# Paired index broadcasts copied from PSUM to SBUF by the Scalar engine, with PSUM banks reassigned and the matmul/interaction schedule re-interleaved

A Trainium2 kernel in raw Bass, reviewed for correctness before it was run.

## The reference

~~~python
import numpy as np
import jax
import jax.numpy as jnp
def _softmax(x, axis=-1):
    return jax.nn.softmax(x, axis=axis)
def _gelu(x):
    return jax.nn.gelu(x, approximate=True)
def _silu(x):
    return jax.nn.silu(x)
def _sigmoid(x):
    return jax.nn.sigmoid(x)
def _layernorm(x, axis=-1, eps=1e-05):
    m = jnp.mean(x, axis=axis, keepdims=True)
    v = jnp.var(x, axis=axis, keepdims=True)
    return (x - m) / jnp.sqrt(v + eps)
def _scatter_add(tgt, idx, src, axis=0):
    return tgt.at[idx].add(src)
def _segment_sum(src, seg, n):
    return jax.ops.segment_sum(src, seg, n)
kernel_name = 'mk_dlrm_tower_d1_rec_r8_3e0854'
def setup_inputs(seed: int=0):
    np.random.seed(seed)
    _w = jnp.asarray
    def _rec_inputs():
        import jax
        import jax.numpy as jnp
        _tk = jax.random.key(seed)
        dense_ctx = jax.random.normal(jax.random.fold_in(_tk, 190), (2048, 16), jnp.float32)
        ids = jnp.stack([jax.random.randint(jax.random.fold_in(_tk, 200 + f), (2048,), 0, v, jnp.int32) for f, v in enumerate([1250, 12500, 125000, 1250, 1000, 1250, 12500, 12500, 12500, 1250, 1250, 1250, 1000, 12500, 12500, 1250, 1000, 1250, 12500, 1000, 12500, 1250, 1000, 1250, 1250, 1000, 1250])], axis=1)
        tbl_0 = 0.05 * jax.random.normal(jax.random.fold_in(_tk, 500 + 0), (1250, 128), jnp.float32)
        tbl_1 = 0.05 * jax.random.normal(jax.random.fold_in(_tk, 500 + 1), (12500, 128), jnp.float32)
        tbl_2 = 0.05 * jax.random.normal(jax.random.fold_in(_tk, 500 + 2), (125000, 128), jnp.float32)
        tbl_3 = 0.05 * jax.random.normal(jax.random.fold_in(_tk, 500 + 3), (1250, 128), jnp.float32)
        tbl_4 = 0.05 * jax.random.normal(jax.random.fold_in(_tk, 500 + 4), (1000, 128), jnp.float32)
        tbl_5 = 0.05 * jax.random.normal(jax.random.fold_in(_tk, 500 + 5), (1250, 128), jnp.float32)
        tbl_6 = 0.05 * jax.random.normal(jax.random.fold_in(_tk, 500 + 6), (12500, 128), jnp.float32)
        tbl_7 = 0.05 * jax.random.normal(jax.random.fold_in(_tk, 500 + 7), (12500, 128), jnp.float32)
        tbl_8 = 0.05 * jax.random.normal(jax.random.fold_in(_tk, 500 + 8), (12500, 128), jnp.float32)
        tbl_9 = 0.05 * jax.random.normal(jax.random.fold_in(_tk, 500 + 9), (1250, 128), jnp.float32)
        tbl_10 = 0.05 * jax.random.normal(jax.random.fold_in(_tk, 500 + 10), (1250, 128), jnp.float32)
        tbl_11 = 0.05 * jax.random.normal(jax.random.fold_in(_tk, 500 + 11), (1250, 128), jnp.float32)
        tbl_12 = 0.05 * jax.random.normal(jax.random.fold_in(_tk, 500 + 12), (1000, 128), jnp.float32)
        tbl_13 = 0.05 * jax.random.normal(jax.random.fold_in(_tk, 500 + 13), (12500, 128), jnp.float32)
        tbl_14 = 0.05 * jax.random.normal(jax.random.fold_in(_tk, 500 + 14), (12500, 128), jnp.float32)
        tbl_15 = 0.05 * jax.random.normal(jax.random.fold_in(_tk, 500 + 15), (1250, 128), jnp.float32)
        tbl_16 = 0.05 * jax.random.normal(jax.random.fold_in(_tk, 500 + 16), (1000, 128), jnp.float32)
        tbl_17 = 0.05 * jax.random.normal(jax.random.fold_in(_tk, 500 + 17), (1250, 128), jnp.float32)
        tbl_18 = 0.05 * jax.random.normal(jax.random.fold_in(_tk, 500 + 18), (12500, 128), jnp.float32)
        tbl_19 = 0.05 * jax.random.normal(jax.random.fold_in(_tk, 500 + 19), (1000, 128), jnp.float32)
        tbl_20 = 0.05 * jax.random.normal(jax.random.fold_in(_tk, 500 + 20), (12500, 128), jnp.float32)
        tbl_21 = 0.05 * jax.random.normal(jax.random.fold_in(_tk, 500 + 21), (1250, 128), jnp.float32)
        tbl_22 = 0.05 * jax.random.normal(jax.random.fold_in(_tk, 500 + 22), (1000, 128), jnp.float32)
        tbl_23 = 0.05 * jax.random.normal(jax.random.fold_in(_tk, 500 + 23), (1250, 128), jnp.float32)
        tbl_24 = 0.05 * jax.random.normal(jax.random.fold_in(_tk, 500 + 24), (1250, 128), jnp.float32)
        tbl_25 = 0.05 * jax.random.normal(jax.random.fold_in(_tk, 500 + 25), (1000, 128), jnp.float32)
        tbl_26 = 0.05 * jax.random.normal(jax.random.fold_in(_tk, 500 + 26), (1250, 128), jnp.float32)
        _rk = jax.random.fold_in(_tk, 7)
        W_top1 = 0.0521996 * jax.random.normal(jax.random.fold_in(_tk, 801), (367, 512), jnp.float32)
        W_top2 = 0.0441942 * jax.random.normal(jax.random.fold_in(_tk, 802), (512, 256), jnp.float32)
        W_top3 = 0.0625 * jax.random.normal(jax.random.fold_in(_tk, 803), (256, 1), jnp.float32)
        b_top1 = jnp.zeros((512,), jnp.float32)
        b_top2 = jnp.zeros((256,), jnp.float32)
        return (dense_ctx, ids, tbl_0, tbl_1, tbl_2, tbl_3, tbl_4, tbl_5, tbl_6, tbl_7, tbl_8, tbl_9, tbl_10, tbl_11, tbl_12, tbl_13, tbl_14, tbl_15, tbl_16, tbl_17, tbl_18, tbl_19, tbl_20, tbl_21, tbl_22, tbl_23, tbl_24, tbl_25, tbl_26, W_top1, b_top1, W_top2, b_top2, W_top3)
    dense_ctx, ids, tbl_0, tbl_1, tbl_2, tbl_3, tbl_4, tbl_5, tbl_6, tbl_7, tbl_8, tbl_9, tbl_10, tbl_11, tbl_12, tbl_13, tbl_14, tbl_15, tbl_16, tbl_17, tbl_18, tbl_19, tbl_20, tbl_21, tbl_22, tbl_23, tbl_24, tbl_25, tbl_26, W_top1, b_top1, W_top2, b_top2, W_top3 = _rec_inputs()
    def _L0_rec_setup():
        import jax, jax.numpy as jnp
        import numpy as np
        NUM_FEATURES = 27
        EMBED_DIM = 128
        BATCH = 4096
        key = jax.random.key(seed)
        inputs = jax.random.normal(key, (BATCH, NUM_FEATURES, EMBED_DIM), dtype=jnp.float32)
        return {'inputs': inputs}
    _L0_rec_all = _L0_rec_setup()
    _L0_rec_in = {k: v for k, v in _L0_rec_all.items() if k in ()}
    del _L0_rec_all
    return {'dense_ctx': dense_ctx, 'ids': ids, 'tbl_0': tbl_0, 'tbl_1': tbl_1, 'tbl_2': tbl_2, 'tbl_3': tbl_3, 'tbl_4': tbl_4, 'tbl_5': tbl_5, 'tbl_6': tbl_6, 'tbl_7': tbl_7, 'tbl_8': tbl_8, 'tbl_9': tbl_9, 'tbl_10': tbl_10, 'tbl_11': tbl_11, 'tbl_12': tbl_12, 'tbl_13': tbl_13, 'tbl_14': tbl_14, 'tbl_15': tbl_15, 'tbl_16': tbl_16, 'tbl_17': tbl_17, 'tbl_18': tbl_18, 'tbl_19': tbl_19, 'tbl_20': tbl_20, 'tbl_21': tbl_21, 'tbl_22': tbl_22, 'tbl_23': tbl_23, 'tbl_24': tbl_24, 'tbl_25': tbl_25, 'tbl_26': tbl_26, 'W_top1': W_top1, 'b_top1': b_top1, 'W_top2': W_top2, 'b_top2': b_top2, 'W_top3': W_top3}
def reference(dense_ctx, ids, tbl_0, tbl_1, tbl_2, tbl_3, tbl_4, tbl_5, tbl_6, tbl_7, tbl_8, tbl_9, tbl_10, tbl_11, tbl_12, tbl_13, tbl_14, tbl_15, tbl_16, tbl_17, tbl_18, tbl_19, tbl_20, tbl_21, tbl_22, tbl_23, tbl_24, tbl_25, tbl_26, W_top1, b_top1, W_top2, b_top2, W_top3):
    import jax
    import jax.numpy as jnp
    def _L0_rec_ref(inputs):
        import jax, jax.numpy as jnp
        import numpy as np
        NUM_FEATURES = 27
        EMBED_DIM = 128
        BATCH = 4096
        interactions = jnp.einsum('bnd,bmd->bnm', inputs, inputs)
        n = inputs.shape[1]
        i, j = jnp.triu_indices(n, k=1)
        return interactions[:, i, j]
    e = jnp.stack([tbl_0[ids[:, 0]], tbl_1[ids[:, 1]], tbl_2[ids[:, 2]], tbl_3[ids[:, 3]], tbl_4[ids[:, 4]], tbl_5[ids[:, 5]], tbl_6[ids[:, 6]], tbl_7[ids[:, 7]], tbl_8[ids[:, 8]], tbl_9[ids[:, 9]], tbl_10[ids[:, 10]], tbl_11[ids[:, 11]], tbl_12[ids[:, 12]], tbl_13[ids[:, 13]], tbl_14[ids[:, 14]], tbl_15[ids[:, 15]], tbl_16[ids[:, 16]], tbl_17[ids[:, 17]], tbl_18[ids[:, 18]], tbl_19[ids[:, 19]], tbl_20[ids[:, 20]], tbl_21[ids[:, 21]], tbl_22[ids[:, 22]], tbl_23[ids[:, 23]], tbl_24[ids[:, 24]], tbl_25[ids[:, 25]], tbl_26[ids[:, 26]]], axis=1)
    z = _L0_rec_ref(e)
    z = z.reshape(z.shape[0], -1)
    h = jnp.concatenate([z, dense_ctx], axis=1)
    h = jnp.maximum(h @ W_top1 + b_top1, 0.0)
    h = jnp.maximum(h @ W_top2 + b_top2, 0.0)
    y = h @ W_top3
    return y
_drawn_inputs = setup_inputs
def setup_inputs(seed=0):
    import zlib
    import numpy as np
    out = dict(_drawn_inputs(seed))
    spreads = {'b_top1': (0.0, 0.1), 'b_top2': (0.0, 0.1)}
    factors = {}
    for name, (base, spread) in spreads.items():
        noise = np.random.default_rng([zlib.crc32(name.encode()), seed]).standard_normal(out[name].shape)
        drawn = base * np.exp(spread * noise) if base else spread * noise
        out[name] = jnp.asarray(drawn.astype(out[name].dtype))
    for name, factor in factors.items():
        out[name] = (out[name] * factor).astype(out[name].dtype)
    return out
~~~

## The kernel before

This version failed with a data race:

~~~text
PsumBankConflict: PSUM bank conflict (core 0): DVE READ(psR) and the earlier PE WRITE(psR) both use PSUM bank 6, partitions 0-31, and nothing orders them: the earlier instruction is PE instruction #18 and engine DVE is only synchronized with PE instructions through #17. Two engines may not access one 2048-byte PSUM bank within the same 32-partition quadrant at the same time, reads included and whether or not their bytes overlap (here partitions 0-124 on PE and 0-124 on DVE): the bank is one single-ported RAM per partition and the hardware does not arbitrate. On trn2 the NEFF runs to completion and NRT reports TRAINIUM_NC_ERROR_TYPE_PSUM_COLLISION (NRT_EXEC_COMPLETED_WITH_ERR, code 1004), a colliding read can return corrupted data and a colliding Activation or DVE write is mostly dropped; measured for every pairing of a PE write, an Activation read or write and a DVE read or write in one block, clean across quadrants and across banks. Order the two with a semaphore wait, or put them on different banks. (neuron-cc's scheduler fences such pairs, in a pass concourse does not run; Tile serializes the accesses to each PSUM bank.)
Prior Instruction I-580 :  PE Matmult out=[dt.float32@psR_set+256:[[512, 125], [1, 256]]] in=[dt.float32r@idsT_set:[[2048, 27], [1, 256]], dt.float32r@select_set+125:[[1000, 27], [1, 125]]] start_tensor_calc=True stop_tensor_calc=True tile_size=(32, 128) tile_position=(0, 0)  update:S[r_done]++1
[cut]
~~~

~~~python
from contextlib import ExitStack
import concourse.bass as bass
from concourse import mybir
ALU = mybir.AluOpType
ACT = mybir.ActivationFunctionType
F32 = mybir.dt.float32
F32R = mybir.dt.float32r
I32 = mybir.dt.int32
P = 128
DMA = 16
SPLIT_ROWS = 125
ONEHOT = (4, 12, 16, 19, 22, 24, 25, 26)
GATHERED = ((0, 1, 4), (5, 1, 4), (9, 1, 3), (13, 1, 3), (17, 3, 3), (18, 3, 2))
def spread(few, many):
    steps, taken = [], 0
    for n, step in enumerate(few):
        steps.append(step)
        upto = len(many) * (n + 1) // len(few)
        steps += many[taken:upto]
        taken = upto
    return steps
def dlrm_tower(nc, dense_ctx, ids, tables, W1, b1, W2, b2, W3, out):
    batch, F = ids.shape
    D = tables[0].shape[1]
    ND = dense_ctx.shape[1]
    H1, H2 = W1.shape[1], W2.shape[1]
    TILES = batch // P
    UT = 2
    UNITS = TILES // UT
    UB = UT * P
    GROUP = 4
    QP = P // GROUP
    PAIRS = F * (F - 1) // 2
    K1 = -(-(PAIRS + ND) // P)
    C1, C2 = H1 // P, H2 // P
    assert D == P and F <= QP and PAIRS + ND == W1.shape[0] and TILES % UT == 0
    TG = [[f0 + step * n for n in range(count)] for f0, step, count in GATHERED]
    NT = len(TG)
    TH = NT // 2
    assert NT % 2 == 0 and sorted(sum(TG, []) + list(ONEHOT)) == list(range(F))
    slot_of = {f: n for n, f in enumerate(sum(TG, []))}
    NF = len(slot_of)
    NO = len(ONEHOT)
    VR = SPLIT_ROWS
    chunks = [tables[f].shape[0] // VR for f in ONEHOT]
    first_chunk = [sum(chunks[:n]) for n in range(NO)]
    CMAX = max(chunks)
    kinds = sorted(set(chunks))
    assert all(tables[f].shape[0] % VR == 0 for f in ONEHOT) and NO % 2 == 0
    SG = 4
    NS = P // GROUP // SG
    VQ, AQ = (0,), (1, 2, 3)
    segments = []
    row = 0
    for i in range(F - 1):
        j = i + 1
        while j < F:
            n = min(F - j, P - row % P)
            segments.append((i, j, n, row // P, row % P))
            row, j = row + n, j + n
    dense_row = (row // P, row % P)
    assert row == PAIRS and row % P + ND <= P
    ZD = DMA * (len(segments) + 1)
    MS = C1 + C2 + 1
    RELUS = C1 + C2
    WEIGHT_DMAS = K1 + 4
    g_steps = [("G", s) for s in range(NS)]
    o_steps = [("O", k) for k in range(NO)]
    t_steps = [("T", q) for q in range(NT)]
    m_steps = [("M", m) for m in range(MS)]
    PHASE_A = spread(t_steps, spread(o_steps[:NS // 2], g_steps) + o_steps[NS // 2:])
    PHASE_B = spread(t_steps, g_steps + m_steps)
    with ExitStack() as ctx:
        def sb(name, shape, dt=F32):
            return ctx.enter_context(nc.sbuf_tensor(name, shape, dt))
        def bank(name):
            return ctx.enter_context(nc.psum_tensor(name, [P, 4, P], F32))
        def sem(name):
            return ctx.enter_context(nc.semaphore(name))
        ids_sb = sb("ids_sb", [P, TILES, F], I32)
        idx = sb("idx", [P, UT, F], I32)
        rows = sb("rows", [P, TILES, QP + ND])
        idsT = sb("idsT", [F, TILES, P], F32R)
        wide = sb("wide", [P, TILES * P])
        denseT = wide[0:ND, :].rearrange("d (t p) -> d t p", t=TILES)
        y_sb = wide[QP:QP + 1, :].rearrange("o (p t) -> o p t", t=TILES)
        W1_sb = sb("W1_sb", [P, K1, H1])
        W2_sb = sb("W2_sb", [P, C1, H2])
        W3_sb = sb("W3_sb", [P, C2])
        b1_sb = sb("b1_sb", [P, C1])
        b2_sb = sb("b2_sb", [P, C2])
        ident = sb("ident", [P, P])
        select = sb("select", [F, NO, VR], F32R)
        number = [sb(f"number{c}", [VR, c], I32) for c in kinds]
        numberf = [sb(f"numberf{c}", [VR, c]) for c in kinds]
        high = sb("high", [VR, sum(chunks), D], F32R)
        low = sb("low", [VR, sum(chunks), D], F32R)
        onehot = [sb(f"onehot{n}", [VR, CMAX, UB], F32R) for n in range(2)]
        E = [sb(f"E{u}", [P, NF, D]) for u in range(UT)]
        ET = sb("ET", [P, UT, P, QP])
        Gs_all = sb("Gs_all", [P, F, P])
        Gs = [Gs_all[P // UT * u:P // UT * u + F, :, :] for u in range(UT)]
        raw = [Gs_all[0:VR, n * F // 2:n * F // 2 + CMAX, :] for n in range(2)]
        Z = sb("Z", [P, K1, UB])
        h1 = sb("h1", [P, C1, UB])
        h2 = sb("h2", [P, C2, UB])
        psT = [bank(f"psT{n}") for n in range(2)]
        psG = [bank(f"psG{n}") for n in range(2)]
        psM = [bank(f"psM{n}") for n in range(2)]
        psR = bank("psR")
        psO = bank("psO")
        def flat(b):
            return b[:, :, :].rearrange("p a b -> p (a b)")
        def half(b, n):
            return flat(b)[:, n * UB:(n + 1) * UB]
        ids_landed = sem("ids_landed")
        dense_landed = sem("dense_landed")
        weights_landed = sem("weights_landed")
        cleared = sem("cleared")
        ident_ready = sem("ident_ready")
        numbers_made = sem("numbers_made")
        rows_ready = sem("rows_ready")
        select_ready = sem("select_ready")
        raw_landed = [sem(f"raw_landed{n}") for n in range(2)]
        high_ready = sem("high_ready")
        low_ready = sem("low_ready")
        idx_ready = sem("idx_ready")
        gathered = [[sem(f"gathered{u}_{q}") for q in range(NT)] for u in range(UT)]
        slot_free = sem("slot_free")
        rows_t_done = sem("rows_t_done")
        rows_t_dve = sem("rows_t_dve")
        rows_t_act = sem("rows_t_act")
        t_done = sem("t_done")
        et_dve = sem("et_dve")
        et_act = sem("et_act")
        r_done = sem("r_done")
        onehot_ready = sem("onehot_ready")
        o_done = sem("o_done")
        o_copied = sem("o_copied")
        g_done = sem("g_done")
        gs_dve = sem("gs_dve")
        gs_act = sem("gs_act")
        z_landed = [sem(f"z_landed{u}") for u in range(UT)]
        m_done = sem("m_done")
        relu_done = sem("relu_done")
        y_ready = sem("y_ready")
        out_landed = sem("out_landed")
        block = ctx.enter_context(nc.Block())
        def wait_since(eng, semaphore, count):
            if not (isinstance(count, int) and count <= 0):
                eng.wait_ge(semaphore, count)
        row_banks = [psT[0], psT[1], psM[0], psM[1]]
        RG = TILES // 4
        assert RG == len(row_banks)
        def weight_rows(c):
            return min(P, W1.shape[0] - c * P)
        @block.sync
        def _(sp):
            sp.dma_start(ids_sb[:], ids.rearrange("(p t) f -> p t f", t=TILES)).then_inc(ids_landed, DMA)
            def load_table(k):
                c = chunks[k]
                sp.dma_start(raw[k % 2][:, 0:c, :], tables[ONEHOT[k]].rearrange("(p c) d -> p c d", c=c))\
                  .then_inc(raw_landed[k % 2], DMA)
            load_table(0)
            sp.dma_start(rows[:, :, QP:], dense_ctx.rearrange("(p t) f -> p t f", t=TILES)).then_inc(dense_landed, DMA)
            load_table(1)
            for k in range(2, NO):
                sp.wait_ge(low_ready, k - 1)
                load_table(k)
            for c in range(K1):
                n = weight_rows(c)
                sp.dma_start(W1_sb[0:n, c, :], W1[c * P:c * P + n, :]).then_inc(weights_landed, DMA)
            sp.dma_start(W2_sb[:], W2.rearrange("(c p) n -> p c n", p=P)).then_inc(weights_landed, DMA)
            with nc.allow_non_contiguous_dma("vectors, once"):
                sp.dma_start(W3_sb[:], W3.rearrange("(c p) n -> p (c n)", p=P)).then_inc(weights_landed, DMA)
                sp.dma_start(b1_sb[:], b1.rearrange("(c p) -> p c", p=P)).then_inc(weights_landed, DMA)
                sp.dma_start(b2_sb[:], b2.rearrange("(c p) -> p c", p=P)).then_inc(weights_landed, DMA)
            sp.wait_ge(rows_t_act, RG)
            def scatter_tile(i, u, first):
                t = UT * i + u
                sp.wait_ge(gs_dve, NS * t + NS)
                sp.wait_ge(gs_act, NS * t + NS)
                if not first:
                    sp.wait_ge(m_done, MS * (i - 1) + C1)
                for fi, j, n, c, r in segments:
                    sp.dma_start(Z[r:r + n, c, u * P:(u + 1) * P], Gs[u][fi:fi + 1, j:j + n, :])\
                      .then_inc(z_landed[u], DMA)
                c, r = dense_row
                sp.dma_start(Z[r:r + ND, c, u * P:(u + 1) * P], denseT[:, bass.ts(t, 1), :])\
                  .then_inc(z_landed[u], DMA)
            for u in range(UT):
                scatter_tile(0, u, True)
            with sp.Fori(1, UNITS) as i:
                for u in range(UT):
                    scatter_tile(i, u, False)
            sp.wait_ge(y_ready, UNITS)
            sp.dma_start(out.rearrange("b o -> o b"), y_sb.rearrange("o p t -> o (p t)")).then_inc(out_landed, DMA)
            sp.wait_ge(out_landed, DMA)
        @block.gpsimd
        def _(pool):
            def gather_tile(i, u, first):
                t = UT * i + u
                pool.wait_ge(idx_ready, t + 1)
                pool.sem_inc(slot_free, 1)
                for q, group in enumerate(TG):
                    if not first:
                        pool.wait_ge(t_done, NT * (t - UT) + q + 1)
                        pool.sem_inc(slot_free, 1)
                    for f in group:
                        pool.indirect_dma_start(
                            E[u][:, slot_of[f], :], None, tables[f],
                            bass.IndirectOffsetOnAxis(ap=idx[:, u, f:f + 1], axis=0),
                        ).then_inc(gathered[u][q], DMA)
            pool.memset(ident[:], 0.0).then_inc(cleared, 1)
            pool.wait_ge(cleared, 1)
            pool.affine_select(out=ident[:], in_=ident[:], compare_op=ALU.not_equal, fill=1.0, base=0,
                               pattern=[[-1, P]], channel_multiplier=1).then_inc(ident_ready, 1)
            for n, c in enumerate(kinds):
                pool.iota(number[n][:], pattern=[[1, c]], base=0, channel_multiplier=c).then_inc(numbers_made, 1)
            for u in range(UT):
                gather_tile(0, u, True)
            with pool.Fori(1, UNITS) as i:
                for u in range(UT):
                    gather_tile(i, u, False)
        @block.tensor
        def _(pe):
            pe.wait_ge(ident_ready, 1)
            pe.wait_ge(rows_ready, 1)
            pe.wait_ge(dense_landed, DMA)
            for g in range(RG):
                for n in range(4):
                    last = pe.transpose(row_banks[g][0:QP + ND, n, :], rows[:, 4 * g + n, :], ident[:])
                last.then_inc(rows_t_done, 1)
            def T(i, u, q, first):
                t = UT * i + u
                pe.wait_ge(gathered[u][q], DMA * len(TG[q]) * (i + 1))
                if q >= 2 or not first:
                    pe.wait_ge(et_act if q % 2 else et_dve, TH * t + q // 2)
                else:
                    pe.wait_ge(rows_t_dve, RG)
                    pe.wait_ge(rows_t_act, RG)
                for n, f in enumerate(TG[q]):
                    last = pe.transpose(psT[q % 2][:, n, :], E[u][:, slot_of[f], :], ident[:])
                last.then_inc(t_done, 1)
            def R(i, k):
                pe.matmul(half(psR, k % 2)[0:VR, :], select[:, k, :], idsT[:, bass.ts(i, UT), :],
                          start=True, stop=True).then_inc(r_done, 1)
            def O(i, k, first, last_unit):
                n = NO * i + k
                pe.wait_ge(onehot_ready, n + 1)
                if not (first and k < 2):
                    pe.wait_ge(o_copied, n - 1)
                for c in range(chunks[k]):
                    for part in (high, low):
                        last = pe.matmul(half(psO, k % 2), part[:, first_chunk[k] + c, :], onehot[k % 2][:, c, :],
                                         start=(c == 0 and part is high), stop=(c == chunks[k] - 1 and part is low))
                last.then_inc(o_done, 1)
                if k + 2 < NO:
                    R(i, k + 2)
                elif not last_unit:
                    R(i + 1, k + 2 - NO)
            def G(i, u, s, first):
                t = UT * i + u
                if s == 0:
                    pe.wait_ge(et_dve, TH * t + TH)
                    pe.wait_ge(et_act, TH * t + TH)
                    pe.wait_ge(o_copied, NO * i + NO)
                if not (first and s < 2):
                    pe.wait_ge(gs_dve, NS * t + s - 1)
                    pe.wait_ge(gs_act, NS * t + s - 1)
                for m in range(SG):
                    b = GROUP * (s * SG + m)
                    stationary = ET[:, u, b:b + GROUP, :].rearrange("d b f -> d (b f)")
                    moving = ET[:, u, b:b + GROUP, 0:F]
                    last = pe.matmul(flat(psG[s % 2])[:, m * GROUP * F:(m + 1) * GROUP * F],
                                     stationary, moving, start=True, stop=True)
                last.then_inc(g_done, 1)
            def M(i, m):
                if m == 0:
                    for u in range(UT):
                        pe.wait_ge(z_landed[u], ZD * i + ZD)
                    wait_since(pe, y_ready, i)
                    wait_since(pe, relu_done, RELUS * i)
                elif m == C1:
                    pe.wait_ge(relu_done, RELUS * i + C1)
                elif m == C1 + C2:
                    pe.wait_ge(relu_done, RELUS * i + RELUS)
                elif m >= 2:
                    pe.wait_ge(relu_done, RELUS * i + m - 1)
                if m < C1:
                    for c in range(K1):
                        n = weight_rows(c)
                        last = pe.matmul(half(psM[m % 2], 0), W1_sb[0:n, c, m * P:(m + 1) * P], Z[0:n, c, :],
                                         start=(c == 0), stop=(c == K1 - 1))
                elif m < C1 + C2:
                    for c in range(C1):
                        last = pe.matmul(half(psM[m % 2], 0), W2_sb[:, c, (m - C1) * P:(m - C1 + 1) * P], h1[:, c, :],
                                         start=(c == 0), stop=(c == C1 - 1))
                else:
                    for c in range(C2):
                        last = pe.matmul(half(psM[0], 0)[0:1, :], W3_sb[:, c:c + 1], h2[:, c, :],
                                         start=(c == 0), stop=(c == C2 - 1))
                last.then_inc(m_done, 1)
            pe.wait_ge(rows_t_dve, RG)
            pe.wait_ge(select_ready, 1)
            R(0, 0)
            R(0, 1)
            def unit(i, first=False, last_unit=False):
                for step, n in PHASE_A:
                    if step == "T":
                        T(i, 0, n, first)
                    elif step == "O":
                        O(i, n, first, last_unit)
                    elif not first:
                        G(i - 1, 1, n, False)
                for step, n in PHASE_B:
                    if step == "T":
                        T(i, 1, n, False)
                    elif step == "G":
                        G(i, 0, n, first)
                    elif not first:
                        M(i - 1, n)
            unit(0, first=True)
            pe.wait_ge(weights_landed, DMA * WEIGHT_DMAS)
            unit(1)
            with pe.Fori(2, UNITS - 1) as i:
                unit(i)
            unit(UNITS - 1, last_unit=True)
            for s in range(NS):
                G(UNITS - 1, 1, s, False)
            for m in range(MS):
                M(UNITS - 1, m)
        def copy_et(eng, copy, i, u, q, first, done):
            t = UT * i + u
            f0, step, count = GATHERED[q]
            eng.wait_ge(t_done, NT * t + q + 1)
            if not first:
                eng.wait_ge(g_done, NS * (t - UT) + NS)
            dst = ET[:, u, :, f0:f0 + step * (count - 1) + 1:step].rearrange("d p f -> d f p")
            copy(dst, psT[q % 2][:, 0:count, :]).then_inc(done, 1)
        def copy_gs(eng, copy, i, u, s, quarters, done):
            t = UT * i + u
            if s == 0:
                wait_since(eng, z_landed[u], ZD * i)
            eng.wait_ge(g_done, NS * t + s + 1)
            for g in quarters:
                src = flat(psG[s % 2])[QP * g:QP * g + F, 0:SG * GROUP * F]\
                    .rearrange("i (n c) -> i n c", c=GROUP * F)[:, :, g * F:(g + 1) * F]
                dst = Gs[u][:, :, s * SG * GROUP:(s + 1) * SG * GROUP]\
                    .rearrange("i j (n c) -> i n j c", c=GROUP)[:, :, :, g]
                last = copy(dst, src)
            last.then_inc(done, 1)
        @block.vector
        def _(dve):
            dve.memset(rows[:, :, F:QP], 0.0)
            dve.wait_ge(ids_landed, DMA)
            for u in range(UT):
                dve.tensor_copy(idx[:, u, :], ids_sb[:, u, :]).then_inc(idx_ready, 1)
            dve.tensor_copy(rows[:, :, 0:F], ids_sb[:]).then_inc(rows_ready, 1)
            dve.memset(ET[:, :, :, F:], 0.0)
            dve.wait_ge(ident_ready, 1)
            for k, f in enumerate(ONEHOT):
                last = dve.tensor_copy(select[:, k, :], ident[0:F, f:f + 1].to_broadcast([F, VR]))
            last.then_inc(select_ready, 1)
            dve.wait_ge(numbers_made, len(kinds))
            for n in range(len(kinds)):
                last = dve.tensor_copy(numberf[n][:], number[n][:])
            last.then_inc(numbers_made, 1)
            for g in range(RG):
                dve.wait_ge(rows_t_done, g + 1)
                dve.tensor_copy(idsT[:, 4 * g:4 * g + 4, :], row_banks[g][0:F, :, :]).then_inc(rows_t_dve, 1)
            def split_low(k):
                c0, c = first_chunk[k], chunks[k]
                dve.wait_ge(high_ready, k + 1)
                dve.tensor_tensor(low[:, c0:c0 + c, :], raw[k % 2][:, 0:c, :],
                                  high[:, c0:c0 + c, :].bitcast(F32), ALU.subtract).then_inc(low_ready, 1)
            def H(i, k, first=False):
                n = NO * i + k
                dve.wait_ge(r_done, n + 1)
                if not first:
                    dve.wait_ge(o_done, n - 1)
                for c in range(chunks[k]):
                    last = dve.tensor_scalar(onehot[k % 2][:, c, :], half(psR, k % 2)[0:VR, :],
                                             numberf[kinds.index(chunks[k])][:, c:c + 1], None, ALU.is_equal)
                last.then_inc(onehot_ready, 1)
            dve.wait_ge(numbers_made, len(kinds) + 1)
            for k in range(2):
                split_low(k)
                H(0, k, True)
            def unit(i, first=False, last_unit=False):
                for step, n in PHASE_A:
                    if step == "T" and n % 2 == 0:
                        copy_et(dve, dve.tensor_copy, i, 0, n, first, et_dve)
                        if n == NT - 2:
                            next_indices(i, 0, last_unit)
                    elif step == "O":
                        if first and n + 2 < NO:
                            split_low(n + 2)
                        if n + 2 < NO:
                            H(i, n + 2)
                        elif not last_unit:
                            H(i + 1, n + 2 - NO)
                    elif step == "G" and not first:
                        copy_gs(dve, dve.tensor_copy, i - 1, 1, n, VQ, gs_dve)
                for step, n in PHASE_B:
                    if step == "T" and n % 2 == 0:
                        copy_et(dve, dve.tensor_copy, i, 1, n, first, et_dve)
                        if n == NT - 2:
                            next_indices(i, 1, last_unit)
                    elif step == "G":
                        copy_gs(dve, dve.tensor_copy, i, 0, n, VQ, gs_dve)
                    elif step == "M" and n == MS - 1 and not first:
                        write_y(i - 1)
            def next_indices(i, u, last_unit):
                if not last_unit:
                    dve.wait_ge(t_done, NT * (UT * i + u) + NT)
                    dve.tensor_copy(idx[:, u:u + 1, :], ids_sb[:, bass.ts(UT * (i + 1) + u, 1), :])\
                       .then_inc(idx_ready, 1)
            def write_y(i):
                dve.wait_ge(m_done, MS * i + MS)
                dve.tensor_copy(y_sb[:, :, bass.ds(UT * i, UT)].rearrange("o p t -> o t p"),
                                half(psM[0], 0)[0:1, :].rearrange("o (t p) -> o t p", t=UT)).then_inc(y_ready, 1)
            unit(0, first=True)
            unit(1)
            with dve.Fori(2, UNITS - 1) as i:
                unit(i)
            unit(UNITS - 1, last_unit=True)
            for s in range(NS):
                copy_gs(dve, dve.tensor_copy, UNITS - 1, 1, s, VQ, gs_dve)
            write_y(UNITS - 1)
        @block.scalar
        def _(act):
            def split_high(k):
                c0, c = first_chunk[k], chunks[k]
                act.wait_ge(raw_landed[k % 2], DMA * (k // 2 + 1))
                act.copy(high[:, c0:c0 + c, :], raw[k % 2][:, 0:c, :]).then_inc(high_ready, 1)
            def copy_o(i, k, first):
                n = NO * i + k
                act.wait_ge(o_done, n + 1)
                if not first:
                    act.wait_ge(g_done, NS * UT * i)
                act.copy(ET[:, :, :, ONEHOT[k]], half(psO, k % 2).rearrange("d (u p) -> d u p", u=UT))\
                   .then_inc(o_copied, 1)
            def relu(i, m):
                act.wait_ge(m_done, MS * i + m + 1)
                h, n, b = (h1, m, b1_sb) if m < C1 else (h2, m - C1, b2_sb)
                act.activation(h[:, n, :], half(psM[m % 2], 0), ACT.Relu, bias=b[:, n:n + 1]).then_inc(relu_done, 1)
            split_high(0)
            for g in range(RG):
                act.wait_ge(rows_t_done, g + 1)
                act.copy(denseT[:, 4 * g:4 * g + 4, :], row_banks[g][QP:QP + ND, :, :]).then_inc(rows_t_act, 1)
            split_high(1)
            def unit(i, first=False):
                for step, n in PHASE_A:
                    if step == "T" and n % 2:
                        copy_et(act, act.copy, i, 0, n, first, et_act)
                    elif step == "O":
                        if first and n + 2 < NO:
                            split_high(n + 2)
                        copy_o(i, n, first)
                    elif step == "G" and not first:
                        copy_gs(act, act.copy, i - 1, 1, n, AQ, gs_act)
                for step, n in PHASE_B:
                    if step == "T" and n % 2:
                        copy_et(act, act.copy, i, 1, n, first, et_act)
                    elif step == "G":
                        copy_gs(act, act.copy, i, 0, n, AQ, gs_act)
                    elif step == "M" and n < RELUS and not first:
                        relu(i - 1, n)
            unit(0, first=True)
            act.wait_ge(weights_landed, DMA * WEIGHT_DMAS)
            unit(1)
            with act.Fori(2, UNITS) as i:
                unit(i)
            for s in range(NS):
                copy_gs(act, act.copy, UNITS - 1, 1, s, AQ, gs_act)
            for m in range(RELUS):
                relu(UNITS - 1, m)
def kernel(**inputs):
    import numpy as np
    import concourse.bacc as bacc
    from concourse.bass_utils import run_bass_kernel_spmd
    nc = bacc.Bacc("TRN2", target_bir_lowering=False, num_devices=1)
    arrays, aps = {}, {}
    for name, value in inputs.items():
        arrays[f"in_{name}"] = np.ascontiguousarray(value)
        a = arrays[f"in_{name}"]
        aps[name] = nc.dram_tensor(f"in_{name}", a.shape, mybir.dt.from_np(a.dtype), kind="ExternalInput").ap()
    batch, features = inputs["ids"].shape
    out = nc.dram_tensor("y_out", (batch, 1), F32, kind="ExternalOutput").ap()
    dlrm_tower(nc, aps["dense_ctx"], aps["ids"], [aps[f"tbl_{f}"] for f in range(features)],
               aps["W_top1"], aps["b_top1"], aps["W_top2"], aps["b_top2"], aps["W_top3"], out)
    result = run_bass_kernel_spmd(nc, [arrays], core_ids=[0])
    return result.results[0]["y_out"]
~~~

## The change

The broadcast of the ids, which the one-hot comparison needs on 125 partitions, is now made two features at a time into the one bank `psR`. ScalarE evacuates that bank to a double-buffered SBUF tile `index`, so VectorE compares from SBUF and never touches `psR`. The tower matmuls shrink to a single bank `psM`, which frees a bank so that `psO` can be split in two. Phase B now alternates G and M steps, so each relu can finish behind an interaction group.

~~~diff
--- before.py
+++ after.py
@@ -45,9 +45,10 @@
     chunks = [tables[f].shape[0] // VR for f in ONEHOT]
     first_chunk = [sum(chunks[:n]) for n in range(NO)]
     CMAX = max(chunks)
     kinds = sorted(set(chunks))
-    assert all(tables[f].shape[0] % VR == 0 for f in ONEHOT) and NO % 2 == 0
+    RP = NO // 2
+    assert all(tables[f].shape[0] % VR == 0 for f in ONEHOT) and NO % 4 == 0
     SG = 4
     NS = P // GROUP // SG
     VQ, AQ = (0,), (1, 2, 3)
     segments = []
@@ -68,9 +69,10 @@
     o_steps = [("O", k) for k in range(NO)]
     t_steps = [("T", q) for q in range(NT)]
     m_steps = [("M", m) for m in range(MS)]
     PHASE_A = spread(t_steps, spread(o_steps[:NS // 2], g_steps) + o_steps[NS // 2:])
-    PHASE_B = spread(t_steps, g_steps + m_steps)
+    PHASE_B = spread(t_steps, [g_steps[0]] + [step for n in range(MS) for step in (m_steps[n], g_steps[n + 1])])
+    assert MS + 1 == NS
     with ExitStack() as ctx:
         def sb(name, shape, dt=F32):
             return ctx.enter_context(nc.sbuf_tensor(name, shape, dt))
         def bank(name):
@@ -94,8 +96,9 @@
         number = [sb(f"number{c}", [VR, c], I32) for c in kinds]
         numberf = [sb(f"numberf{c}", [VR, c]) for c in kinds]
         high = sb("high", [VR, sum(chunks), D], F32R)
         low = sb("low", [VR, sum(chunks), D], F32R)
+        index = sb("index", [VR, 2, 2, UB])
         onehot = [sb(f"onehot{n}", [VR, CMAX, UB], F32R) for n in range(2)]
         E = [sb(f"E{u}", [P, NF, D]) for u in range(UT)]
         ET = sb("ET", [P, UT, P, QP])
         Gs_all = sb("Gs_all", [P, F, P])
@@ -105,11 +108,11 @@
         h1 = sb("h1", [P, C1, UB])
         h2 = sb("h2", [P, C2, UB])
         psT = [bank(f"psT{n}") for n in range(2)]
         psG = [bank(f"psG{n}") for n in range(2)]
-        psM = [bank(f"psM{n}") for n in range(2)]
+        psM = bank("psM")
         psR = bank("psR")
-        psO = bank("psO")
+        psO = [bank(f"psO{n}") for n in range(2)]
         def flat(b):
             return b[:, :, :].rearrange("p a b -> p (a b)")
         def half(b, n):
             return flat(b)[:, n * UB:(n + 1) * UB]
@@ -133,8 +136,9 @@
         t_done = sem("t_done")
         et_dve = sem("et_dve")
         et_act = sem("et_act")
         r_done = sem("r_done")
+        index_ready = sem("index_ready")
         onehot_ready = sem("onehot_ready")
         o_done = sem("o_done")
         o_copied = sem("o_copied")
         g_done = sem("g_done")
@@ -148,9 +152,9 @@
         block = ctx.enter_context(nc.Block())
         def wait_since(eng, semaphore, count):
             if not (isinstance(count, int) and count <= 0):
                 eng.wait_ge(semaphore, count)
-        row_banks = [psT[0], psT[1], psM[0], psM[1]]
+        row_banks = [psT[0], psT[1], psG[0], psG[1]]
         RG = TILES // 4
         assert RG == len(row_banks)
         def weight_rows(c):
             return min(P, W1.shape[0] - c * P)
@@ -241,25 +245,31 @@
                     pe.wait_ge(rows_t_act, RG)
                 for n, f in enumerate(TG[q]):
                     last = pe.transpose(psT[q % 2][:, n, :], E[u][:, slot_of[f], :], ident[:])
                 last.then_inc(t_done, 1)
-            def R(i, k):
-                pe.matmul(half(psR, k % 2)[0:VR, :], select[:, k, :], idsT[:, bass.ts(i, UT), :],
-                          start=True, stop=True).then_inc(r_done, 1)
+            def R(i, r):
+                for n in range(2):
+                    last = pe.matmul(half(psR, n)[0:VR, :], select[:, 2 * r + n, :], idsT[:, bass.ts(i, UT), :],
+                                     start=True, stop=True)
+                last.then_inc(r_done, 1)
             def O(i, k, first, last_unit):
                 n = NO * i + k
                 pe.wait_ge(onehot_ready, n + 1)
                 if not (first and k < 2):
                     pe.wait_ge(o_copied, n - 1)
+                if k % 2:
+                    pe.wait_ge(index_ready, RP * i + k // 2 + 2)
                 for c in range(chunks[k]):
                     for part in (high, low):
-                        last = pe.matmul(half(psO, k % 2), part[:, first_chunk[k] + c, :], onehot[k % 2][:, c, :],
+                        last = pe.matmul(half(psO[k % 2], 0), part[:, first_chunk[k] + c, :], onehot[k % 2][:, c, :],
                                          start=(c == 0 and part is high), stop=(c == chunks[k] - 1 and part is low))
                 last.then_inc(o_done, 1)
-                if k + 2 < NO:
-                    R(i, k + 2)
-                elif not last_unit:
-                    R(i + 1, k + 2 - NO)
+                if k % 2:
+                    r = k // 2 + 2
+                    if r < RP:
+                        R(i, r)
+                    elif not last_unit:
+                        R(i + 1, r - RP)
             def G(i, u, s, first):
                 t = UT * i + u
                 if s == 0:
                     pe.wait_ge(et_dve, TH * t + TH)
@@ -279,32 +289,28 @@
                 if m == 0:
                     for u in range(UT):
                         pe.wait_ge(z_landed[u], ZD * i + ZD)
                     wait_since(pe, y_ready, i)
-                    wait_since(pe, relu_done, RELUS * i)
-                elif m == C1:
-                    pe.wait_ge(relu_done, RELUS * i + C1)
-                elif m == C1 + C2:
-                    pe.wait_ge(relu_done, RELUS * i + RELUS)
-                elif m >= 2:
-                    pe.wait_ge(relu_done, RELUS * i + m - 1)
+                else:
+                    pe.wait_ge(relu_done, RELUS * i + m)
                 if m < C1:
                     for c in range(K1):
                         n = weight_rows(c)
-                        last = pe.matmul(half(psM[m % 2], 0), W1_sb[0:n, c, m * P:(m + 1) * P], Z[0:n, c, :],
+                        last = pe.matmul(half(psM, 0), W1_sb[0:n, c, m * P:(m + 1) * P], Z[0:n, c, :],
                                          start=(c == 0), stop=(c == K1 - 1))
                 elif m < C1 + C2:
                     for c in range(C1):
-                        last = pe.matmul(half(psM[m % 2], 0), W2_sb[:, c, (m - C1) * P:(m - C1 + 1) * P], h1[:, c, :],
+                        last = pe.matmul(half(psM, 0), W2_sb[:, c, (m - C1) * P:(m - C1 + 1) * P], h1[:, c, :],
                                          start=(c == 0), stop=(c == C1 - 1))
                 else:
                     for c in range(C2):
-                        last = pe.matmul(half(psM[0], 0)[0:1, :], W3_sb[:, c:c + 1], h2[:, c, :],
+                        last = pe.matmul(half(psM, 0)[0:1, :], W3_sb[:, c:c + 1], h2[:, c, :],
                                          start=(c == 0), stop=(c == C2 - 1))
                 last.then_inc(m_done, 1)
             pe.wait_ge(rows_t_dve, RG)
             pe.wait_ge(select_ready, 1)
             R(0, 0)
+            pe.wait_ge(index_ready, 1)
             R(0, 1)
             def unit(i, first=False, last_unit=False):
                 for step, n in PHASE_A:
                     if step == "T":
@@ -375,13 +381,13 @@
                 dve.tensor_tensor(low[:, c0:c0 + c, :], raw[k % 2][:, 0:c, :],
                                   high[:, c0:c0 + c, :].bitcast(F32), ALU.subtract).then_inc(low_ready, 1)
             def H(i, k, first=False):
                 n = NO * i + k
-                dve.wait_ge(r_done, n + 1)
+                dve.wait_ge(index_ready, RP * i + k // 2 + 1)
                 if not first:
                     dve.wait_ge(o_done, n - 1)
                 for c in range(chunks[k]):
-                    last = dve.tensor_scalar(onehot[k % 2][:, c, :], half(psR, k % 2)[0:VR, :],
+                    last = dve.tensor_scalar(onehot[k % 2][:, c, :], index[:, k // 2 % 2, k % 2, :],
                                              numberf[kinds.index(chunks[k])][:, c:c + 1], None, ALU.is_equal)
                 last.then_inc(onehot_ready, 1)
             dve.wait_ge(numbers_made, len(kinds) + 1)
             for k in range(2):
@@ -418,9 +424,9 @@
                        .then_inc(idx_ready, 1)
             def write_y(i):
                 dve.wait_ge(m_done, MS * i + MS)
                 dve.tensor_copy(y_sb[:, :, bass.ds(UT * i, UT)].rearrange("o p t -> o t p"),
-                                half(psM[0], 0)[0:1, :].rearrange("o (t p) -> o t p", t=UT)).then_inc(y_ready, 1)
+                                half(psM, 0)[0:1, :].rearrange("o (t p) -> o t p", t=UT)).then_inc(y_ready, 1)
             unit(0, first=True)
             unit(1)
             with dve.Fori(2, UNITS - 1) as i:
                 unit(i)
@@ -438,27 +444,41 @@
                 n = NO * i + k
                 act.wait_ge(o_done, n + 1)
                 if not first:
                     act.wait_ge(g_done, NS * UT * i)
-                act.copy(ET[:, :, :, ONEHOT[k]], half(psO, k % 2).rearrange("d (u p) -> d u p", u=UT))\
+                act.copy(ET[:, :, :, ONEHOT[k]], half(psO[k % 2], 0).rearrange("d (u p) -> d u p", u=UT))\
                    .then_inc(o_copied, 1)
+            def copy_index(i, r, first=False):
+                n = RP * i + r
+                act.wait_ge(r_done, n + 1)
+                if not first:
+                    act.wait_ge(onehot_ready, 2 * n - 2)
+                act.copy(index[:, r % 2, :, :], flat(psR)[0:VR, :].rearrange("v (n b) -> v n b", n=2))\
+                   .then_inc(index_ready, 1)
             def relu(i, m):
                 act.wait_ge(m_done, MS * i + m + 1)
                 h, n, b = (h1, m, b1_sb) if m < C1 else (h2, m - C1, b2_sb)
-                act.activation(h[:, n, :], half(psM[m % 2], 0), ACT.Relu, bias=b[:, n:n + 1]).then_inc(relu_done, 1)
+                act.activation(h[:, n, :], half(psM, 0), ACT.Relu, bias=b[:, n:n + 1]).then_inc(relu_done, 1)
             split_high(0)
             for g in range(RG):
                 act.wait_ge(rows_t_done, g + 1)
                 act.copy(denseT[:, 4 * g:4 * g + 4, :], row_banks[g][QP:QP + ND, :, :]).then_inc(rows_t_act, 1)
             split_high(1)
-            def unit(i, first=False):
+            copy_index(0, 0, True)
+            copy_index(0, 1, True)
+            def unit(i, first=False, last_unit=False):
                 for step, n in PHASE_A:
                     if step == "T" and n % 2:
                         copy_et(act, act.copy, i, 0, n, first, et_act)
                     elif step == "O":
                         if first and n + 2 < NO:
                             split_high(n + 2)
                         copy_o(i, n, first)
+                        r = n // 2 + 2
+                        if n % 2 and r < RP:
+                            copy_index(i, r)
+                        elif n % 2 and not last_unit:
+                            copy_index(i + 1, r - RP)
                     elif step == "G" and not first:
                         copy_gs(act, act.copy, i - 1, 1, n, AQ, gs_act)
                 for step, n in PHASE_B:
                     if step == "T" and n % 2:
@@ -469,10 +489,11 @@
                         relu(i - 1, n)
             unit(0, first=True)
             act.wait_ge(weights_landed, DMA * WEIGHT_DMAS)
             unit(1)
-            with act.Fori(2, UNITS) as i:
+            with act.Fori(2, UNITS - 1) as i:
                 unit(i)
+            unit(UNITS - 1, last_unit=True)
             for s in range(NS):
                 copy_gs(act, act.copy, UNITS - 1, 1, s, AQ, gs_act)
             for m in range(RELUS):
                 relu(UNITS - 1, m)
~~~

## The check

The check is the build for the chip, then a run in the instruction-level simulator with its race detector on. The run must end, and the outputs must be finite and agree with the reference within bounds. The ways it can end:

A. it passes
B. a data race: two accesses to the same memory (SBUF, PSUM or DRAM) that nothing orders, a PSUM bank conflict among them
C. a semaphore race: a wait that different increments can meet, or an increment or clear that is not ordered with a wait and can change what the wait sees
D. deadlock or hang: instructions wait on each other for ever, whether the build finds the cycle, the simulator stops, or the run times out
E. NaN or inf turns up in an output or on the way
F. wrong values: finite, but they differ from the reference by more than the check allows
G. a read of memory that was never written or still holds another tile's data, or an access out of bounds
H. the build refuses the kernel: no space, an operand or instruction that the hardware rules do not allow, or a check of the builder such as low-precision accumulation
I. the chip stops the program with an error

## The review, before the run

Constants: UNITS=8, UT=2, NO=8, RP=4, NS=8, MS=7, RELUS=6, NT=6, TH=3, chunks 8 or 10.

**The old fault, `psR`.** PE writes both halves in `R` and only ACT reads them, in `copy_index` after `act.wait_ge(r_done, n + 1)`. Before the next `R`, PE waits `index_ready`: 1 before R(0,1), then `RP * i + k // 2 + 2` in odd O steps. The Trainium skill ("PSUM — Partial Sum Buffer") asks for ordering by bank and quadrant, and this gives it. Safe.

**`index` slots.** `copy_index` for pair n waits `onehot_ready` 2n-2, so both H steps of pair n-2 are finished. H waits `index_ready` RP*i + k//2 + 1. Safe.

**`psO`, `onehot`.** Reuse waits `o_copied` n-1 and `o_done` n-1. Safe.

**`psM`.** Every M with m ≥ 1 waits for the previous relu, and M0 waits `y_ready`. Safe.

**`psG` as row banks.** PE waits `rows_t_dve` and `rows_t_act` before any G. DVE reads quadrant 0 and ACT the other quadrants. Safe.

**`raw` inside `Gs_all`.** The first G waits `o_copied` 8, which follows the last `split_low`. Safe.

**Space.** SBUF needs about 205,800 bytes per partition of about 212,800 usable. PSUM uses 2+2+1+1+2 = 8 banks. Both fit. The new operands have matching shapes, and `index` is written on all 125 partitions read.

**ACT against PE, unit 1, phase A.** The expanded list is T0 O0 G0 T1 G1 O1 G2 T2 G3 O2 G4 T3 …, and PE, DVE and ACT walk it.

- ACT reaches O0 first: `copy_o(1, 0, False)` runs `act.wait_ge(g_done, NS * UT * i)`, which asks for 16.
- Unit 0 issues only G(0,0,0..7), so `g_done` is 8. The other eight are G(0,1,0..7), which PE issues in this same phase A.
- PE runs T0, O0, G(0,1,0), T1, G(0,1,1) and O1. O1's waits are met: `o_copied` 8, `index_ready` 6. `g_done` is now 10.
- G(0,1,2) needs bank `psG[0]` back: `pe.wait_ge(gs_act, NS * t + s - 1)` with t=1, s=2 asks for 9.
- `gs_act` is 8. The ninth increment is ACT's `copy_gs(0, 1, 0)` at step G0, behind the blocked `copy_o(1, 0)` in ACT's in-order stream.

ACT waits for PE to finish eight G steps, and PE can issue two before it needs ACT. That is a cycle. The 16 is not over-cautious: `copy_o` writes `ET[:, :, :, ONEHOT[k]]` for both tiles, and G(0,1) still reads tile 1. The order O0-before-G is unchanged by the edit; the earlier version stopped at PE instruction 18 and never got there.

**A second place, last unit.** In O, `if k % 2: pe.wait_ge(index_ready, RP * i + k // 2 + 2)` has no `last_unit` guard. At i=7, k=7 it asks for 28+3+2 = 33. ACT makes 2 + 7*4 + 2 = 32 index copies. The R this wait protects is skipped there, so the wait could never be met even if the first cycle were removed.

**Unit 0 on its own.** R(0,2) waits `index_ready` 2, R(0,3) waits 3, O(0,5) waits 4 and O(0,7) waits 5. ACT supplies each after the matching `copy_o`. Table loads gate on `low_ready`, which DVE raises two steps ahead. No cycle and no unordered access found, so nothing should fail before unit 1.

**Numerics.** Ids below 1250 broadcast through a one-row selection, and the high/low split keeps table precision. No concern found; the run does not get far enough to compare.

Least trust: `copy_o`'s wait on `g_done` against its place in PHASE_A, then the unguarded `index_ready` wait.

A 1%, B 3%, C 1%, D 92%, E 0.5%, F 0.5%, G 0.5%, H 1%, I 0.5%
Forecast: D.

## The result

The version deadlocked.

~~~text
DeadlockException: Deadlock detected!
simulate(): machine quiescent with 26 timeline(s) still parked — deadlock:
  core 0 I-108: parked on SemWait { wait: SyncWait { sync_type: semaphore, id: 138, ant_name: Some("gs_dve"), wait_mode: sem_ge_imm, wait_value: Some(16), wait_reg: None }, receive_overhead_ns: 0 }
  core 0 I-2360: parked on SemWait { wait: SyncWait { sync_type: semaphore, id: 137, ant_name: Some("g_done"), wait_mode: sem_ge_imm, wait_value: Some(11), wait_reg: None }, receive_overhead_ns: 7 }
  core 0 I-2362: parked on DeviceAcquire { device: Engine { engine: DVE, component: WAIT_STAGE }, role: OTHER, parts: DeviceParts { mask: 65535, mode: 0 } }
  core 0 I-3004: parked on SemWait { wait: SyncWait { sync_type: semaphore, id: 137, ant_name: Some("g_done"), wait_mode: sem_ge_imm, wait_value: Some(16), wait_reg: None }, receive_overhead_ns: 8 }
  core 0 I-3006: parked on DeviceAcquire { device: Engine { engine: Activation, component: WAIT_STAGE }, role: OTHER, parts: DeviceParts { mask: 65535, mode: 0 } }
  core 0 I-3007: parked on DeviceAcquire { device: Engine { engine: Activation, component: WAIT_STAGE }, role: OTHER, parts: DeviceParts { mask: 65535, mode: 0 } }
  core 0 I-3008: parked on DeviceAcquire { device: Engine { engine: Activation, component: WAIT_STAGE }, role: OTHER, parts: DeviceParts { mask: 65535, mode: 0 } }
  core 0 I-3010: parked on DeviceAcquire { device: Engine { engine: Activation, component: WAIT_STAGE }, role: OTHER, parts: DeviceParts { mask: 65535, mode: 0 } }
  core 0 I-379: parked on SemWait { wait: SyncWait { sync_type: semaphore, id: 112, ant_name: Some("idx_ready"), wait_mode: sem_ge_reg, wait_value: None, wait_reg: Some("Pool_tmp_376") }, receive_overhead_ns: 8 }
  core 0 I-926: parked on DeviceAcquire { device: Engine { engine: PE, component: WAIT_STAGE }, role: OTHER, parts: DeviceParts { mask: 65535, mode: 0 } }
  core 0 I-926: parked on SemWait { wait: SyncWait { sync_type: semaphore, id: 139, ant_name: Some("gs_act"), wait_mode: sem_ge_imm, wait_value: Some(9), wait_reg: None }, receive_overhead_ns: 29 }
  core 0 I-927: parked on DeviceAcquire { device: Engine { engine: PE, component: WAIT_STAGE }, role: OTHER, parts: DeviceParts { mask: 65535, mode: 0 } }
  core 0 I-928: parked on DeviceAcquire { device: Engine { engine: PE, component: WAIT_STAGE }, role: OTHER, parts: DeviceParts { mask: 65535, mode: 0 } }
  core 0 I-929: parked on DeviceAcquire { device: Engine { engine: PE, component: WAIT_STAGE }, role: OTHER, parts: DeviceParts { mask: 65535, mode: 0 } }
[cut]
~~~

## The repair

A later version passed the same check. Against the failing version:

~~~diff
--- before.py
+++ after.py
@@ -69,7 +69,7 @@
     o_steps = [("O", k) for k in range(NO)]
     t_steps = [("T", q) for q in range(NT)]
     m_steps = [("M", m) for m in range(MS)]
-    PHASE_A = spread(t_steps, spread(o_steps[:NS // 2], g_steps) + o_steps[NS // 2:])
+    PHASE_A = spread(t_steps, g_steps + o_steps)
     PHASE_B = spread(t_steps, [g_steps[0]] + [step for n in range(MS) for step in (m_steps[n], g_steps[n + 1])])
     assert MS + 1 == NS
     with ExitStack() as ctx:
@@ -256,19 +256,17 @@
                 pe.wait_ge(onehot_ready, n + 1)
                 if not (first and k < 2):
                     pe.wait_ge(o_copied, n - 1)
-                if k % 2:
+                r = k // 2 + 2
+                indices_follow = k % 2 and (r < RP or not last_unit)
+                if indices_follow:
                     pe.wait_ge(index_ready, RP * i + k // 2 + 2)
                 for c in range(chunks[k]):
                     for part in (high, low):
                         last = pe.matmul(half(psO[k % 2], 0), part[:, first_chunk[k] + c, :], onehot[k % 2][:, c, :],
                                          start=(c == 0 and part is high), stop=(c == chunks[k] - 1 and part is low))
                 last.then_inc(o_done, 1)
-                if k % 2:
-                    r = k // 2 + 2
-                    if r < RP:
-                        R(i, r)
-                    elif not last_unit:
-                        R(i + 1, r - RP)
+                if indices_follow:
+                    R(i + r // RP, r % RP)
             def G(i, u, s, first):
                 t = UT * i + u
                 if s == 0:
@@ -397,8 +395,8 @@
                 for step, n in PHASE_A:
                     if step == "T" and n % 2 == 0:
                         copy_et(dve, dve.tensor_copy, i, 0, n, first, et_dve)
-                        if n == NT - 2:
-                            next_indices(i, 0, last_unit)
+                    elif step == "T" and n == NT - 1:
+                        next_indices(i, 0, last_unit)
                     elif step == "O":
                         if first and n + 2 < NO:
                             split_low(n + 2)
@@ -411,8 +409,8 @@
                 for step, n in PHASE_B:
                     if step == "T" and n % 2 == 0:
                         copy_et(dve, dve.tensor_copy, i, 1, n, first, et_dve)
-                        if n == NT - 2:
-                            next_indices(i, 1, last_unit)
+                    elif step == "T" and n == NT - 1:
+                        next_indices(i, 1, last_unit)
                     elif step == "G":
                         copy_gs(dve, dve.tensor_copy, i, 0, n, VQ, gs_dve)
                     elif step == "M" and n == MS - 1 and not first:
~~~

## Which parts matter

Each of these was run through the same check:

- the repair without its part at lines 266 to 271 (from `if k % 2:`) of the failing version: passed the check
- the repair without its part at lines 414 to 415 (from `if n == NT - 2:`) of the failing version: passed the check
- only the part of the repair at lines 72 to 72 (from `PHASE_A = spread(t_steps, spread(o_steps[:NS // 2], g_steps) + o_steps`) of the failing version: deadlocked, as before
- only the part of the repair at lines 259 to 259 (from `if k % 2:`) of the failing version: deadlocked, as before
- only the part of the repair at lines 400 to 401 (from `if n == NT - 2:`) of the failing version: deadlocked, as before
- only the part of the repair at lines 414 to 415 (from `if n == NT - 2:`) of the failing version: deadlocked, as before

## Why

**The fault.** Two lines cause it. The schedule line is `PHASE_A = spread(t_steps, spread(o_steps[:NS // 2], g_steps) + o_steps[NS // 2:])`. The wait is `act.wait_ge(g_done, NS * UT * i)` in `copy_o`. Neither is in the change.

`PHASE_A` expands to T0 O0 G0 T1 G1 O1 G2 T2 G3 O2 G4 T3 G5 O3 T4 G6 G7 O4 T5 O5 O6 O7. The engines with work in these steps walk it in this order.

In unit 1, ACT reaches O0 and runs `copy_o(1, 0)`, which asks `g_done` for 8 * 2 * 1 = 16. Unit 0 gave 8, one per G(0,0,s). The other eight are G(0,1,s), issued by PE in this same phase.

PE runs O0, G0, G1 and O1, taking `g_done` to 10. At G2 it needs bank `psG[0]` back: `pe.wait_ge(gs_act, NS * t + s - 1)` with t=1, s=2 asks for 9. `gs_act` is 8. The ninth increment is ACT's `copy_gs` at step G0, which follows O0 in ACT's stream. ACT at O0 waits for PE's G7. PE at G2 waits for ACT's G0.

The message shows this state: `g_done` wait_value 16, `gs_act` 9, and DVE on `g_done` 11, which is `copy_gs(0, 1, 2)` (8+2+1). SP on `gs_dve` 16 is `scatter_tile(0, 1, True)`. SP and DVE are victims of the cycle. Pool's `idx_ready` wait prints no value; the count is consistent with it waiting on the stalled DVE.

**A second fault behind it.** In the last unit `pe.wait_ge(index_ready, RP * i + k // 2 + 2)` at i=7, k=7 asks for 33. ACT makes 2 + 7*4 + 2 = 32 copies. The R it would guard is skipped.

**The repair.** Line 72 becomes `spread(t_steps, g_steps + o_steps)`. All eight G steps now precede O0, so ACT has finished its own G7 copy, which itself needs `g_done` 16, before `copy_o(1, 0)`. The wait stays and still protects both tiles of `ET`. For this cycle it is a cure.

Line 72 alone still deadlocked. Its message is not shown, but a count gives one place. The new order is T0 G0 G1 T1 G2 G3 G4 T2 G5 G6 G7 T3 O0 O1 T4 O2 O3 O4 T5 O5 O6 O7.

- DVE at T4 calls `next_indices`, which waits `t_done` for T5.
- PE between T4 and T5 reaches O4, which needs the onehot from H(i,4). DVE makes that at O2, after T4.

PE waits for DVE's O2, and DVE waits for PE's T5, already in unit 0. Lines 400-401 move `next_indices` in phase A to T5 and remove this. In the failing order O2 precedes T4, so that move answers the new order and not the printed deadlock.

Line 259 becomes `if indices_follow:`, which drops the unreachable wait for 33. Alone it deadlocked, since the first cycle remains.

**What has nothing to do with it.** The repair passed without lines 266-271, which only restate the same R calls. It passed without 414-415: in phase B only G5 and M5 lie between T4 and T5, and neither needs a DVE step after T4. Dropping both at once is not run.

**Not settled.** The repair without line 72, without 259 or without 400-401 is not run. That each is needed rests on the counts. That lines 72, 259 and 400-401 together suffice is not run as such.

## On a chip

It would hang on a chip too: PE and ACT each wait on a semaphore that only the other's later instruction can raise, and the code holds no other increment. The Trainium skill ("Debugging Trainium Hangs") lists an unsatisfiable set of semaphore waits as a cause of kernel hangs, and says an execute that outlives its limit ends in `NRT_TIMEOUT` or in status 1204. No chip run is shown.

## The review in hindsight

The review was right in letter and cause. The deciding step was to expand `PHASE_A` into its real order and read it once per engine: "ACT reaches O0 first: `copy_o(1, 0, False)` runs `act.wait_ge(g_done, NS * UT * i)`, which asks for 16." It then counted PE forward to "t=1, s=2 asks for 9". Both numbers stand in the tool's message. The `g_done` value of 10 is not printed, but DVE's wait for 11 fits it.

It looked beyond the changed lines. The schedule line and the `copy_o` wait were both unchanged, and the earlier run had stopped on a bank conflict before reaching them.

It also found the wait for 33 against 32 copies, which the repair removes at line 259. No run shows that hang by itself; the arithmetic carries it.

No flaw that bears on the forecast shows; one slip is that `index_ready` 2 comes from ACT's `copy_index(0, 1, True)` before any `copy_o`, not after one. The `next_indices` placement that the repair moves was harmless in the failing order, so the review had no reason to list it.

## What to carry to other kernels

When several engines walk one shared step list, write the list out and check each wait: the step that raises the semaphore must be reachable without any later step of the waiter. A run that stopped early on a race says nothing about the order of steps it never reached, so unchanged schedule lines need the same count. Reordering steps to break one cycle can close another, as the count for line 72 alone indicates (that run deadlocked), so recheck every wait against the new order. Where an action is skipped in the last trip, check whether the wait guarding it can still be met, and whether it orders anything else before skipping it too.
